# A change to a kernel

A Trainium2 kernel in raw Bass. Each change is traced through the code before it is run; then its result is given, and at the end why.

## The inputs

From the reference program:

~~~python
kernel_name = 'mk_adaln_d1_jaxref_r4_1663d6'
~~~

The reference program's inputs, by name, type and shape:

~~~text
L0_attn_hidden_states: float32 [2, 2048, 512]
L0_attn_in_proj_w: float32 [2048, 512]
L0_attn_conv_w: float32 [1024, 1, 4]
L0_attn_conv_b: float32 [1024]
L0_attn_x_proj_w: float32 [160, 1024]
L0_attn_dt_proj_w: float32 [1024, 128]
L0_attn_dt_proj_b: float32 [1024]
L0_attn_A_log: float32 [1024, 16]
L0_attn_D: float32 [1024]
L0_attn_out_proj_w: float32 [512, 1024]
L0_ffn_factors: float32 [8, 512, 512]
L0_ffn_bias: float32 [512]
L0_c: float32 [2, 512]
L0_wmod: float32 [512, 3072]
~~~

## The kernel

This version passes the check below. Parts that the changes do not touch are left out, as marked.

~~~python
from contextlib import ExitStack
import math
import concourse.bass as bass
from concourse import mybir
F32 = mybir.dt.float32
ALU = mybir.AluOpType
ACT = mybir.ActivationFunctionType
P = 128
BATCH, SEQ, DIM = 2, 2048, 512
E, N, TAPS, RANK_DT = 1024, 16, 4, 128
RANK = 8
EPS = 1e-5
ROWS = 256
LB = ROWS // P
CHUNKS = BATCH * SEQ // ROWS
KD = DIM // P
KE = E // P
PAIRS = KE // 2
UNITS = N * PAIRS
STEPS = UNITS // 2
HALF = E // 2
RING = 4
UB_RING = 8
CONV_B, DT_B, SKIP, A_AT = TAPS, TAPS + 1, TAPS + 2, TAPS + 3
CHAN = A_AT + N
SA, CA, SB, CB = range(4)
STAGED = [0, 1, 2, 5, 3, 4] + list(range(1, RANK))
MODS = 6
A_JOBS, C_JOBS = (8, 9), 7
def wait(eng, sem, value):
    if not (isinstance(value, int) and value <= 0):
        eng.wait_ge(sem, value)
def build(nc, x, win_t, xp_t, dt_t, wo_t, chan, cond_t, wmod, factors, bias, out):
    x_rows = x.rearrange("b (n t p) d -> b n p t d", t=LB, p=P)
# ... lines 35 to 40 left out
    b_dram = nc.dram_tensor("b_scratch", (2, N * ROWS), F32).ap()
    with ExitStack() as ctx:
        def sb(name, shape):
            return ctx.enter_context(nc.sbuf_tensor(name, shape, F32))
        def bank(name):
            return ctx.enter_context(nc.psum_tensor(name, [P, 512], F32))
        def sem(name):
            return ctx.enter_context(nc.semaphore(name))
# ... lines 49 to 53 left out
        ga = sb("ga", [P, BATCH, DIM])
        gb = sb("gb", [P, BATCH, DIM])
# ... lines 56 to 88 left out
        xc = sb("xc", [P, LB, DIM])
        yg = sb("yg", [P, KE, ROWS])
        z2 = pre_z[:, 0:LB * DIM].rearrange("p (t d) -> p t d", t=LB)
# ... lines 92 to 100 left out
        bank_a = [bank(f"bank_a{i}") for i in range(2)]
        bank_c = [bank(f"bank_c{i}") for i in range(2)]
        ub_made, decay_made, scanned, turned = sem("ub_made"), sem("decay_made"), sem("scanned"), sem("turned")
        summed, carried = sem("summed"), sem("carried")
        ub_product, seam_decay, seam_made, seam_zeroed = sem("ub_product"), sem("seam_decay"), sem("seam_made"), sem("seam_zeroed")
        a_full = [sem(f"a_full{i}") for i in range(2)]
        a_free = [sem(f"a_free{i}") for i in range(2)]
        c_full = [sem(f"c_full{i}") for i in range(2)]
        c_free = [sem(f"c_free{i}") for i in range(2)]
        xa_loaded, bn_a, stats_a, norm_a, z_a = sem("xa_loaded"), sem("bn_a"), sem("stats_a"), sem("norm_a"), sem("z_a")
        pre_made, tap_done, tanh_h_made, skip_made = sem("pre_made"), sem("tap_done"), sem("tanh_h_made"), sem("skip_made")
        soft_exp, soft_ln, dt_made, u_made = sem("soft_exp"), sem("soft_ln"), sem("dt_made"), sem("u_made")
        b_stored, h_copied = sem("b_stored"), sem("h_copied")
        b_loaded = [sem(f"b_loaded{i}") for i in range(2)]
        xc_loaded, bn_c, stats_c, norm_c, z_c = sem("xc_loaded"), sem("bn_c"), sem("stats_c"), sem("norm_c"), sem("z_c")
        tanh_g_made, o_scaled, f_scaled, out_stored = sem("tanh_g_made"), sem("o_scaled"), sem("f_scaled"), sem("out_stored")
        small_loaded, win_h_loaded, xp_loaded, late_loaded = sem("small_loaded"), sem("win_h_loaded"), sem("xp_loaded"), sem("late_loaded")
        stage_loaded = [sem(f"stage_loaded{i}") for i in range(2)]
        stage_used = [sem(f"stage_used{i}") for i in range(2)]
        consts_made, rate_exp, cond_tanh, prep = sem("consts_made"), sem("rate_exp"), sem("cond_tanh"), sem("prep")
        bias_scaled = sem("bias_scaled")
        mods_made, rows_abs, rows_sign, rows_made, ident_set = sem("mods_made"), sem("rows_abs"), sem("rows_sign"), sem("rows_made"), sem("ident_set")
        block = ctx.enter_context(nc.Block())
        def rounds(eng, one_round):
            one_round(0, 0, 0, None)
            with eng.Fori(0, CHUNKS // 2 - 1) as i:
                one_round(2 * i + 1, 1, i + 1, i)
                one_round(2 * i + 2, 0, i + 1, i)
            one_round(CHUNKS - 1, 1, None, CHUNKS // 2 - 1)
        @block.sync
        def _(sp):
            def load_stage(j):
                src = wmod_v[STAGED[j]] if j < MODS else fac_v[STAGED[j]]
                if j >= 2:
                    sp.wait_ge(stage_used[j % 2], j // 2)
                if j == 3:
                    sp.wait_ge(a_full[0], A_JOBS[0])
                    sp.wait_ge(a_full[1], A_JOBS[1])
                sp.dma_start(staged[j % 2], src).then_inc(stage_loaded[j % 2], 16)
            def store_b(c, par):
                sp.wait_ge(a_free[1], A_JOBS[1] * c + 4)
                sp.dma_start(b_dram[par].rearrange("(n r) -> n r", n=N), bc_s[0:N, :]).then_inc(b_stored, 16)
            def load_b(c, par, h):
                wait(sp, ub_made, STEPS * (c - 1) + (h + 1) * STEPS // 2)
                sp.wait_ge(b_stored, 16 * c + 16)
                if isinstance(c, int) and c == 0 and h == 1:
                    sp.wait_ge(stage_used[0], 2)
                    sp.wait_ge(stage_used[1], 2)
                n0 = h * N // 2
                src = b_dram[par:par + 1, n0 * ROWS:(n0 + N // 2) * ROWS].to_broadcast([P, N * ROWS // 2])
                sp.dma_start(b_all[:, n0:n0 + N // 2, :].rearrange("p n r -> p (n r)"), src).then_inc(b_loaded[h], 16)
# ... lines 152 to 164 left out
            load_b(0, 0, 0)
            def one_round(c, par, la, lc):
                if la is not None:
                    sp.wait_ge(xa_loaded, 16)
# ... lines 169 to 171 left out
                    else:
                        sp.wait_ge(c_full[0], C_JOBS * (c - 1) + 1)
                    sp.dma_start(xa[:, :, :], x_rows[1 - par, la]).then_inc(xa_loaded, 16)
                if lc is not None:
                    sp.wait_ge(rows_made, 2 * BATCH)
                    wait(sp, out_stored, 16 * (c - 1))
                    sp.dma_start(xc[:, :, :], x_rows[1 - par, lc]).then_inc(xc_loaded, 16)
                if isinstance(c, int) and c == 0:
                    for j in range(2, 5):
                        load_stage(j)
                load_b(c, par, 1)
                if isinstance(c, int) and c == 0:
                    for j in range(5, len(STAGED)):
                        load_stage(j)
                if la is not None:
                    store_b(c + 1, 1 - par)
                    load_b(c + 1, 1 - par, 0)
                if lc is not None:
                    store_out(c - 1, 1 - par, lc)
            def store_out(c, par, lc):
                sp.wait_ge(c_free[0], C_JOBS * c + C_JOBS)
                sp.wait_ge(c_free[1], C_JOBS * c + C_JOBS)
                sp.dma_start(out_rows[par, lc], xc[:, :, :]).then_inc(out_stored, 16)
            rounds(sp, one_round)
            last = CHUNKS - 1
            sp.wait_ge(out_stored, 16 * last)
            sp.dma_start(xc[:, :, :], x_rows[1, CHUNKS // 2 - 1]).then_inc(xc_loaded, 16)
            store_out(last, 1, CHUNKS // 2 - 1)
            sp.wait_ge(out_stored, 16 * CHUNKS)
            sp.wait_ge(b_stored, 16 * CHUNKS)
        @block.gpsimd
        def _(pool):
            pool.memset(ident[:, :], 1.0).then_inc(ident_set, 1)
            pool.wait_ge(ident_set, 1)
            pool.affine_select(out=ident[:, :], in_=ident[:, :], compare_op=ALU.is_equal, fill=0.0, base=0,
                               pattern=[[-1, P]], channel_multiplier=1).then_inc(consts_made, 1)
            for i, value in enumerate((-0.5, EPS, -1.0)):
                last = pool.memset(small[:, i, :], value)
            last.then_inc(ident_set, 1)
            for b in range(BATCH):
                pool.memset(carry[b][:, :, :], 0.0)
                last = pool.memset(hist[b][:, :, :], 0.0)
            last.then_inc(consts_made, 1)
            pool.memset(ones_row[:, :], 1.0).then_inc(consts_made, 1)
            pool.wait_ge(ident_set, 2)
            def norm(c, mv, nrm, stats, chain, used):
                pool.wait_ge(stats, c + 1)
                wait(pool, used, c)
                pool.tensor_tensor(nrm[:, 0, :], mv[:, :, 1], small[:, 1, :], ALU.add).then_inc(chain, 1)
                pool.tensor_tensor(nrm[:, 1, :], mv[:, :, 0], small[:, 2, :], ALU.mult).then_inc(chain, 1)
                pool.wait_ge(chain, 4 * c + 2)
                pool.tensor_tensor(nrm[:, 2, :], nrm[:, 0, :], small[:, 0, :], ALU.pow).then_inc(chain, 1)
                pool.wait_ge(chain, 4 * c + 3)
                pool.tensor_tensor(nrm[:, 3, :], nrm[:, 1, :], nrm[:, 2, :], ALU.mult).then_inc(chain, 1)
            def norm_before(c):
                norm(c, mv_a, nrm_a, stats_a, norm_a, z_a)
            def norm_after(c):
                norm(c, mv_c, nrm_c, stats_c, norm_c, z_c)
            def make_u(c, par, h):
                k = slice(h * KE // 2, (h + 1) * KE // 2)
                pool.wait_ge(dt_made, 2 * c + h + 1)
                pool.tensor_tensor(u[par][:, k, :], dt[par][:, k, :], hc[:, k, :], ALU.mult).then_inc(u_made, 1)
            def make_seam(c, par):
                pool.wait_ge(seam_decay, c + 1)
                wait(pool, carried, STEPS * (c - 1))
                odd = carry[par][:, :, :].rearrange("p n (q j) -> p n q j", j=2)[:, :, :, 1]
                pool.tensor_tensor(seam[par][:, :, :], seam[par][:, :, :], odd, ALU.mult).then_inc(seam_made, 1)
            def make_ub(c, par, s):
                n, q, slot = s // 2, 2 * (s % 2), 2 * s % UB_RING
                if s == 0:
                    pool.wait_ge(u_made, 2 * c + 2)
                if s % (STEPS // 2) == 0:
                    pool.wait_ge(b_loaded[s // (STEPS // 2)], 16 * c + 16)
                wait(pool, scanned, UNITS * c + 2 * s - UB_RING + 2)
                product = ub[:, slot:slot + 2, :, :].rearrange("p g j r -> p (g j) r")
                pool.tensor_tensor(product, u[par][:, 2 * q:2 * q + 4, :],
                                   b_all[:, n:n + 1, :].to_broadcast([P, 4, ROWS]), ALU.mult).then_inc(ub_product, 1)
                if s == 0:
                    make_seam(c, par)
                    pool.wait_ge(seam_made, c + 1)
                pool.wait_ge(ub_product, STEPS * c + s + 1)
                first = ub[:, slot:slot + 2, 1, 0]
                pool.tensor_tensor(first, first, seam[par][:, n, q:q + 2], ALU.add).then_inc(ub_made, 1)
            norm_before(0)
            make_u(0, 0, 0)
            make_u(0, 0, 1)
            def one_round(c, par, la, lc):
                for s in range(STEPS):
                    make_ub(c, par, s)
                    if la is not None:
                        if s == 4:
                            norm_before(c + 1)
                        if s == 31:
                            make_u(c + 1, 1 - par, 0)
                            make_u(c + 1, 1 - par, 1)
                    if lc is not None and s == 21:
                        norm_after(c - 1)
            rounds(pool, one_round)
            norm_after(CHUNKS - 1)
        @block.scalar
        def _(act):
            def decays(c, par, g):
                n, q = g // PAIRS, g % PAIRS
                if g == 0:
                    act.wait_ge(dt_made, 2 * c + 2)
                wait(act, scanned, UNITS * c + g - 1)
                for j in range(2):
                    e = 2 * q + j
                    last = act.activation(decay[g % 2][:, j * ROWS + j:(j + 1) * ROWS], dt[par][:, e, j:], ACT.Exp,
                                          scale=decay_rate[:, e, n:n + 1])
                last.then_inc(decay_made, 1)
            def keep_carry(c, par, s):
                n, eh, slot = s // 2, s % 2, 2 * (s % 2)
                act.wait_ge(scanned, UNITS * c + 2 * s + 2)
                act.activation(carry[par][:, n, 4 * eh:4 * eh + 4].rearrange("p (a j) -> p a j", a=2),
                               state[:, slot:slot + 2, :, ROWS - 1], ACT.Copy).then_inc(carried, 1)
            def normalize(c, nrm, src, dst, chain, done):
                act.wait_ge(chain, 4 * c + 4)
                for t in range(LB):
                    last = act.activation(dst[:, t, :], src[:, t, :], ACT.Identity,
                                          bias=nrm[:, 3, t:t + 1], scale=nrm[:, 2, t:t + 1])
                last.then_inc(done, 1)
            def modulate(src, dst, j, b, shift, scale):
                for i in range(2):
                    k = 2 * j + i
                    last = act.activation(dst[:, k, :], src[:, i * ROWS:(i + 1) * ROWS], ACT.Identity,
                                          bias=mods[:, shift, k, b:b + 1], scale=mods[:, scale, k, b:b + 1])
                return last
            def z_before(c):
                normalize(c, nrm_a, xa, xa, norm_a, z_a)
            def modulate_before(c, par, j):
                act.wait_ge(a_full[j], A_JOBS[j] * c + 1)
                if not isinstance(c, int) or c >= 2:
                    act.wait_ge(c_full[1], C_JOBS * (c - 2) + 2)
                modulate(bank_a[j], hT[par], j, par, SA, CA).then_inc(a_free[j], 1)
            def copy_h(c, par, q):
                i, bk = q % 2, bank_a[q % 2]
                h = bk[:, :].rearrange("p (j r) -> p j r", j=2)
                pair = slice(2 * q, 2 * q + 2)
                act.wait_ge(a_full[i], A_JOBS[i] * c + 2 + q // 2)
                wait(act, tap_done, 6 * (4 * c + q - 1))
                step = 3 * (PAIRS * c + q)
                act.activation(pre[i][:, :, 0:TAPS - 1], hist[par][:, pair, :], ACT.Copy).then_inc(h_copied, 1)
                act.activation(pre[i][:, :, TAPS - 1:], h, ACT.Copy).then_inc(h_copied, 1)
                act.wait_ge(h_copied, step + 1)
                act.activation(hist[par][:, pair, :], h[:, :, ROWS - TAPS + 1:], ACT.Copy).then_inc(h_copied, 1)
                act.wait_ge(h_copied, step + 3)
                for j in range(2):
                    e = 2 * q + j
                    last = act.activation(h[:, j, :], h[:, j, :], ACT.Identity,
                                          bias=conv[:, e, TAPS:TAPS + 1], scale=conv[:, e, TAPS - 1:TAPS])
                last.then_inc(pre_made, 1)
            def tanh_before(c, q):
                act.wait_ge(tap_done, 6 * (4 * c + q + 1))
                if q == 0 and (not isinstance(c, int) or c >= 2):
                    act.wait_ge(c_free[1], C_JOBS * (c - 2) + 2)
                if q:
                    act.wait_ge(a_free[(q - 1) % 2], A_JOBS[(q - 1) % 2] * c + 2 + (q - 1) // 2)
                act.activation(tanh_s[:, :], bank_a[q % 2][:, :], ACT.Tanh).then_inc(tanh_h_made, 1)
            def skip(c, q):
                act.wait_ge(a_free[q % 2], A_JOBS[q % 2] * c + 2 + q // 2)
                if not isinstance(c, int) or c >= 2:
                    act.wait_ge(c_full[1], C_JOBS * (c - 2) + 5)
                if isinstance(c, int) and c == 1:
                    act.wait_ge(stage_used[1], len(STAGED) // 2)
                for e in (2 * q, 2 * q + 1):
                    last = act.activation(yg[:, e, :], hc[:, e, :], ACT.Identity, scale=ch[:, e, SKIP:SKIP + 1])
                last.then_inc(skip_made, 1)
            def copy_dt(c):
                act.wait_ge(a_full[0], A_JOBS[0] * c + 4)
                act.activation(dtr[:, :], bank_a[0][:, 0:ROWS], ACT.Copy).then_inc(a_free[0], 1)
            def copy_b_c(c):
                act.wait_ge(a_full[1], A_JOBS[1] * c + 4)
                wait(act, b_stored, 16 * c)
                act.activation(bc_s[:, :], bank_a[1][0:2 * N, 0:ROWS], ACT.Copy).then_inc(a_free[1], 1)
            def copy_c(c, par):
                act.wait_ge(a_full[1], A_JOBS[1] * c + 7)
                if not isinstance(c, int) or c >= 2:
                    act.wait_ge(summed, STEPS * (c - 1))
                turned_bc = bank_a[1][:, 0:LB * 2 * N].rearrange("p (t n) -> p t n", t=LB)
                act.activation(c_rows[par][:, :, :], turned_bc[:, :, N:], ACT.Copy).then_inc(a_free[1], 1)
            def split_dt(c, par, q):
                act.wait_ge(a_full[q % 2], A_JOBS[q % 2] * c + 5 + q // 2)
                if not isinstance(c, int) or c >= 2:
                    act.wait_ge(ub_made, STEPS * (c - 1))
                for j in range(2):
                    e, src = 2 * q + j, bank_a[q % 2][:, j * ROWS:(j + 1) * ROWS]
                    act.activation(dt[par][:, e, :], src, ACT.Relu, bias=ch[:, e, DT_B:DT_B + 1])
                    last = act.activation(u[par][:, e, :], src, ACT.Abs, bias=ch[:, e, DT_B:DT_B + 1])
                last.then_inc(a_free[q % 2], 1)
            def soft_exps(c, par):
                act.wait_ge(a_free[0], A_JOBS[0] * c + 6)
                act.wait_ge(a_free[1], A_JOBS[1] * c + 6)
                act.activation(u[par][:, :, :], u[par][:, :, :], ACT.Exp, scale=-1.0).then_inc(soft_exp, 1)
            def soft_logs(c, par):
                act.wait_ge(soft_exp, c + 1)
                for h in range(2):
                    k = slice(h * KE // 2, (h + 1) * KE // 2)
                    act.activation(u[par][:, k, :], u[par][:, k, :], ACT.Ln, bias=1.0).then_inc(soft_ln, 1)
            def seam_decays(c, par):
                act.wait_ge(dt_made, 2 * c + 2)
                wait(act, ub_made, STEPS * (c - 1))
                for q in range(PAIRS):
                    e = 2 * q + 1
                    last = act.activation(seam[par][:, :, q], decay_rate[:, e, :], ACT.Exp, scale=dt[par][:, e, 0:1])
                last.then_inc(seam_decay, 1)
            def start_acc(c, par, j):
                t, eh = j // 2, j % 2
                act.wait_ge(a_full[j % 2], A_JOBS[j % 2] * c + 7 + j % 2 + j // 2)
                if isinstance(c, int) and c == 1:
                    act.wait_ge(stage_used[0], (len(STAGED) + 1) // 2)
                act.activation(acc[par][:, t, eh * HALF:(eh + 1) * HALF], bank_a[j % 2][:, :],
                               ACT.Copy).then_inc(a_free[j % 2], 1)
            def tanh_gate(c, q):
                act.wait_ge(c_full[q % 2], C_JOBS * c + q // 2 + 1)
                if q == 0:
                    prepared = min(c + 1, CHUNKS - 1) if isinstance(c, int) else c + 1
                    act.wait_ge(b_stored, 16 * (prepared + 1))
                    act.wait_ge(a_full[1], A_JOBS[1] * prepared + 7)
                if q:
                    act.wait_ge(c_free[(q - 1) % 2], C_JOBS * c + (q - 1) // 2 + 1)
                act.activation(tanh_s[:, :], bank_c[q % 2][:, :], ACT.Tanh, scale=0.5).then_inc(tanh_g_made, 1)
            def z_after(c):
                if not isinstance(c, int) or c + 2 < CHUNKS:
                    act.wait_ge(tap_done, 6 * PAIRS * (c + 3))
                normalize(c, nrm_c, xc, z2, norm_c, z_c)
            def modulate_after(c, par, j):
                act.wait_ge(c_full[j], C_JOBS * c + 6)
                if j == 0 and not (isinstance(c, int) and c >= CHUNKS - 2):
                    act.wait_ge(a_full[0], A_JOBS[0] * (c + 2) + 1)
                    act.wait_ge(a_full[1], A_JOBS[1] * (c + 2) + 1)
                modulate(bank_c[j], h2T, j, par, SB, CB).then_inc(c_free[j], 1)
            def rows_absolute(i):
                act.wait_ge(stage_used[i], 2)
                wait(act, rows_made, BATCH * i)
                for b in range(BATCH):
                    last = act.activation(xc[:, b, :], bank_c[b][:, :], ACT.Abs)
                last.then_inc(rows_abs, 1)
# ... lines 410 to 436 left out
            def one_round(c, par, la, lc):
                first = isinstance(c, int) and c == 0
                for s in range(STEPS):
                    decays(c, par, 2 * s)
                    decays(c, par, 2 * s + 1)
                    if s:
                        keep_carry(c, par, s - 1)
                    elif not first:
                        keep_carry(c - 1, 1 - par, STEPS - 1)
                    if first and s in (2, 5):
                        rows_absolute(s // 3)
                    if la is not None:
                        if s == 3:
                            z_before(c + 1)
                        if s == 5:
                            modulate_before(c + 1, 1 - par, 0)
                            modulate_before(c + 1, 1 - par, 1)
                        if s in (8, 10, 13, 15):
                            copy_h(c + 1, 1 - par, {8: 0, 10: 1, 13: 2, 15: 3}[s])
                        if s in (9, 11, 14, 16):
                            tanh_before(c + 1, {9: 0, 11: 1, 14: 2, 16: 3}[s])
                        if s == 18:
                            skip(c + 1, 0)
                            skip(c + 1, 1)
                        if s == 19:
                            copy_dt(c + 1)
                        if s == 20:
                            copy_b_c(c + 1)
                            skip(c + 1, 2)
                            skip(c + 1, 3)
                        if 22 <= s <= 25:
                            split_dt(c + 1, 1 - par, s - 22)
                        if s == 26:
                            soft_exps(c + 1, 1 - par)
                        if s == 27:
                            copy_c(c + 1, 1 - par)
                            start_acc(c + 1, 1 - par, 0)
                            soft_logs(c + 1, 1 - par)
                        if s == 29:
                            start_acc(c + 1, 1 - par, 1)
                            start_acc(c + 1, 1 - par, 2)
                        if s == 31:
                            start_acc(c + 1, 1 - par, 3)
                            seam_decays(c + 1, 1 - par)
                    if lc is not None:
                        if s in (0, 2, 4):
                            tanh_gate(c - 1, {0: 1, 2: 2, 4: 3}[s])
# ... lines 484 to 499 left out
        def _(pe):
            def turn_states(c, g):
                s, q = g // 2, g % 2
                pe.wait_ge(scanned, UNITS * c + g + 1)
                if q == 0:
                    wait(pe, summed, STEPS * c + s)
                for j in range(2):
                    for t in range(LB):
                        at = (2 * q + j) * P
                        last = pe.transpose(turn[t][:, at:at + P], state[:, g % RING, j, t * P:(t + 1) * P], ident[:, :])
                last.then_inc(turned, 1)
            def turn_x(c, j):
                pe.wait_ge(z_a, c + 1)
                wait(pe, a_free[j], A_JOBS[j] * c)
                for i in range(2):
                    for t in range(LB):
                        k = 2 * j + i
                        last = pe.transpose(bank_a[j][:, i * ROWS + t * P:i * ROWS + (t + 1) * P],
                                            xa[:, t, k * P:(k + 1) * P], ident[:, :])
                last.then_inc(a_full[j], 1)
            def project_in(dst, full, hTc, m0, q, j):
                m = m0 + 2 * q + j
                for k in range(KD):
                    last = pe.matmul(dst[:, j * ROWS:(j + 1) * ROWS], win[:, k, m * P:(m + 1) * P], hTc[:, k, :],
                                     start=(k == 0), stop=(k == KD - 1))
                if j == 1:
                    last.then_inc(full, 1)
            def project_h(c, par, q, j):
                if j == 0:
                    pe.wait_ge(a_free[q % 2], A_JOBS[q % 2] * c + 1 + q // 2)
                    if q == 0:
                        pe.wait_ge(a_free[1], A_JOBS[1] * c + 1)
                project_in(bank_a[q % 2], a_full[q % 2], hT[par], 0, q, j)
            def project_dt(c, q):
                if q == 0:
                    pe.wait_ge(a_free[0], A_JOBS[0] * c + 3)
                    pe.wait_ge(a_free[1], A_JOBS[1] * c + 2)
                if q == PAIRS - 1:
                    pe.wait_ge(a_free[1], A_JOBS[1] * c + 3)
                for k in (2 * q, 2 * q + 1):
                    last = pe.matmul(bank_a[0][:, 0:ROWS], xp[:, k, 0:RANK_DT], hc[:, k, :], start=(k == 0), stop=(k == KE - 1))
                if q == PAIRS - 1:
                    last.then_inc(a_full[0], 1)
            def project_b_c(c, q):
                for k in (2 * q, 2 * q + 1):
                    last = pe.matmul(bank_a[1][0:2 * N, 0:ROWS], xp[:, k, RANK_DT:], hc[:, k, :],
                                     start=(k == 0), stop=(k == KE - 1))
                if q == PAIRS - 1:
                    last.then_inc(a_full[1], 1)
            def turn_b_c(c):
                for t in range(LB):
                    last = pe.transpose(bank_a[1][:, t * 2 * N:(t + 1) * 2 * N], bc_s[:, t * P:(t + 1) * P],
                                        ident[0:2 * N, 0:2 * N])
                last.then_inc(a_full[1], 1)
            def expand_dt(c, q):
                pe.wait_ge(a_free[q % 2], A_JOBS[q % 2] * c + 4 + q // 2)
                for j in range(2):
                    m = 2 * q + j
                    last = pe.matmul(bank_a[q % 2][:, j * ROWS:(j + 1) * ROWS], dtw[:, m * P:(m + 1) * P], dtr[:, :],
                                     start=True, stop=True)
                last.then_inc(a_full[q % 2], 1)
            def turn_skip(c, j):
                t, eh = j // 2, j % 2
                if j == 0:
                    pe.wait_ge(a_free[1], A_JOBS[1] * c + 6)
                pe.wait_ge(skip_made, PAIRS * c + 2 * eh + 2)
                pe.wait_ge(a_free[j % 2], A_JOBS[j % 2] * c + 6 + j % 2 + j // 2)
                for i in range(4):
                    last = pe.transpose(bank_a[j % 2][:, i * P:(i + 1) * P], yg[:, 4 * eh + i, t * P:(t + 1) * P],
                                        ident[:, :])
                last.then_inc(a_full[j % 2], 1)
            def project_gate(c, par, q, j):
                if j == 0:
                    wait(pe, c_free[q % 2], C_JOBS * c + q // 2)
                project_in(bank_c[q % 2], c_full[q % 2], hT[par], KE, q, j)
            def turn_sums(c, par, q):
                if q == 0:
                    pe.wait_ge(summed, STEPS * (c + 1))
                pe.wait_ge(c_free[q % 2], C_JOBS * c + 2 + q // 2)
                for j in range(2):
                    for t in range(LB):
                        m = 2 * q + j
                        last = pe.transpose(bank_c[q % 2][:, j * ROWS + t * P:j * ROWS + (t + 1) * P],
                                            acc[par][:, t, m * P:(m + 1) * P], ident[:, :])
                last.then_inc(c_full[q % 2], 1)
            def project_out(c, t, q):
                if q == 0:
                    pe.wait_ge(c_free[t], C_JOBS * c + 4)
                pe.wait_ge(c_free[q % 2], C_JOBS * c + 3 + q // 2)
                for k in (2 * q, 2 * q + 1):
                    last = pe.matmul(bank_c[t][:, :], yg[:, k, t * P:(t + 1) * P], wo[:, k, :],
                                     start=(k == 0), stop=(k == KE - 1))
                if q == PAIRS - 1:
                    last.then_inc(c_full[t], 1)
            def turn_z(c, j):
                pe.wait_ge(z_c, c + 1)
                pe.wait_ge(c_free[j], C_JOBS * c + 5)
                for i in range(2):
                    for t in range(LB):
                        k = 2 * j + i
                        last = pe.transpose(bank_c[j][:, i * ROWS + t * P:i * ROWS + (t + 1) * P],
                                            z2[:, t, k * P:(k + 1) * P], ident[:, :])
                last.then_inc(c_full[j], 1)
            def ffn_bias(c, t):
                pe.wait_ge(c_free[0], C_JOBS * c + 6)
                pe.wait_ge(c_free[1], C_JOBS * c + 6)
                pe.matmul(bank_c[t][:, :], ones_row[:, :], bias_row[:, :], start=True, stop=False)
            def project_ffn(c, t, ks):
                for k in ks:
                    last = pe.matmul(bank_c[t][:, :], h2T[:, k, t * P:(t + 1) * P], ffn[:, k, :],
                                     start=False, stop=(k == KD - 1))
                if k == KD - 1:
                    last.then_inc(c_full[t], 1)
            def mod_columns(j):
                pe.wait_ge(stage_loaded[j % 2], 16 * (j // 2 + 1))
# ... lines 615 to 655 left out
            def one_round(c, par, la, lc):
                first = isinstance(c, int) and c == 0
                for s in range(STEPS):
# ... lines 659 to 689 left out
                            turn_b_c(c + 1)
                        if s == 27:
                            turn_skip(c + 1, 1)
                            turn_skip(c + 1, 2)
                        if s == 29:
                            turn_skip(c + 1, 3)
                    if lc is not None:
                        if 0 <= s <= 2:
                            project_gate(c - 1, 1 - par, (s + 5) // 2, (s + 1) % 2)
                        if s == 3:
                            turn_sums(c - 1, 1 - par, 0)
                        if s == 5:
                            turn_sums(c - 1, 1 - par, 1)
                            turn_sums(c - 1, 1 - par, 2)
                        if s == 7:
                            turn_sums(c - 1, 1 - par, 3)
                    if la is not None and 5 <= s <= 8:
                        project_h(c + 1, 1 - par, (s - 5) // 2, (s - 5) % 2)
                    if lc is not None:
                        if 8 <= s <= 10:
                            project_out(c - 1, 0, s - 8)
                        if s == 13:
                            project_out(c - 1, 0, 3)
                        if s in (14, 15):
                            project_out(c - 1, 1, s - 14)
# ... lines 715 to 725 left out
                            project_ffn(c - 1, 0, (1, 2))
                        if s == 23:
                            project_ffn(c - 1, 0, (3,))
                            ffn_bias(c - 1, 1)
                            project_ffn(c - 1, 1, (0,))
                        if s == 24:
                            project_ffn(c - 1, 1, (1, 2))
                        if s == 25:
                            project_ffn(c - 1, 1, (3,))
                    if s in (26, 27, 29, 30):
                        project_gate(c, par, (s - 26) // 3, {26: 0, 27: 1, 29: 0, 30: 1}[s])
                    if s == 31:
                        project_gate(c, par, 2, 0)
                    if la is not None and s == 19:
                        expand_dt(c + 1, 0)
            rounds(pe, one_round)
            last = CHUNKS - 1
            project_gate(last, 1, 2, 1)
            project_gate(last, 1, 3, 0)
            project_gate(last, 1, 3, 1)
            for q in range(PAIRS):
                turn_sums(last, 1, q)
            for t in range(LB):
                for q in range(PAIRS):
                    project_out(last, t, q)
            turn_z(last, 0)
# ... lines 752 to 756 left out
        def _(dve):
            def scan(c, par, g):
                n, q = g // PAIRS, g % PAIRS
                dve.wait_ge(decay_made, UNITS * c + g + 1)
                if g % 2 == 0:
                    dve.wait_ge(ub_made, STEPS * c + g // 2 + 1)
                wait(dve, turned, UNITS * c + g - RING + 1)
                wait(dve, carried, STEPS * c + (g - RING) // 2 + 1)
                dve.tensor_tensor_scan(state[:, g % RING, :, :].rearrange("p j r -> p (j r)"), decay[g % 2][:, :],
                                       ub[:, g % UB_RING, :, :].rearrange("p j r -> p (j r)"),
                                       carry[par][:, n, 2 * q:2 * q + 1], ALU.mult, ALU.add).then_inc(scanned, 1)
            def add_states(c, par, s):
                n, eh = s // 2, s % 2
# ... lines 770 to 779 left out
            def stats(c, src, stat, bn, used):
                wait(dve, used, 4 * c)
                for t in range(LB):
                    last = dve.bn_stats(stat[:, t, :], src[:, t, :])
                last.then_inc(bn, 1)
            def means(stat, mv, done):
                for t in range(LB):
                    last = dve.bn_aggr(mv[:, t, :], stat[:, t, :])
                last.then_inc(done, 1)
            def stats_before(c):
                dve.wait_ge(xa_loaded, 16 * c + 16)
                stats(c, xa, stat_a, bn_a, norm_a)
            def taps(c, q):
                bk = bank_a[q % 2]
                dve.wait_ge(pre_made, PAIRS * c + q + 1)
                for k in range(TAPS - 1):
                    for j in range(2):
                        e, part = 2 * q + j, bk[:, j * ROWS:(j + 1) * ROWS]
                        if k:
                            dve.wait_ge(tap_done, 6 * (4 * c + q) + 2 * (k - 1) + j + 1)
                        dve.scalar_tensor_tensor(out=part, in0=pre[q % 2][:, j, k:k + ROWS], scalar=conv[:, e, k:k + 1],
                                                 in1=part, op0=ALU.mult, op1=ALU.add).then_inc(tap_done, 1)
            def silu_before(c, q):
                dve.wait_ge(tanh_h_made, PAIRS * c + q + 1)
                if q == 0:
                    wait(dve, u_made, 2 * c)
                    wait(dve, skip_made, PAIRS * c)
                dve.scalar_tensor_tensor(out=hc[:, 2 * q:2 * q + 2, :].rearrange("p k r -> p (k r)"), in0=tanh_s[:, :],
                                         scalar=1.0, in1=bank_a[q % 2][:, :], op0=ALU.add,
                                         op1=ALU.mult).then_inc(a_free[q % 2], 1)
            def add_dt(c, par, h):
                k = slice(h * KE // 2, (h + 1) * KE // 2)
                dve.wait_ge(soft_ln, 2 * c + h + 1)
                dve.tensor_tensor(dt[par][:, k, :], dt[par][:, k, :], u[par][:, k, :], ALU.add).then_inc(dt_made, 1)
            def silu_gate(c, q):
                if q == 0:
                    done = min(c + 2, CHUNKS) if isinstance(c, int) else c + 2
                    dve.wait_ge(a_full[0], A_JOBS[0] * done)
                    dve.wait_ge(a_full[1], A_JOBS[1] * done)
                dve.wait_ge(tanh_g_made, PAIRS * c + q + 1)
                dve.scalar_tensor_tensor(out=yg[:, 2 * q:2 * q + 2, :].rearrange("p k r -> p (k r)"), in0=tanh_s[:, :],
                                         scalar=1.0, in1=bank_c[q % 2][:, :], op0=ALU.add,
                                         op1=ALU.mult).then_inc(c_free[q % 2], 1)
            def gate_sums(c, q):
                dve.wait_ge(c_full[q % 2], C_JOBS * c + 3 + q // 2)
                part = yg[:, 2 * q:2 * q + 2, :].rearrange("p k r -> p (k r)")
                dve.tensor_tensor(part, bank_c[q % 2][:, :], part, ALU.mult).then_inc(c_free[q % 2], 1)
            def residual(c, t, job, gates, par, chain):
                dve.wait_ge(c_full[t], C_JOBS * c + job)
                dve.tensor_tensor(bank_c[t][:, :], bank_c[t][:, :], gates[:, par, :], ALU.mult).then_inc(chain, 1)
                dve.wait_ge(chain, LB * c + t + 1)
                dve.tensor_tensor(xc[:, t, :], bank_c[t][:, :], xc[:, t, :], ALU.add).then_inc(c_free[t], 1)
            def residual_mixer(c, par, t):
                if t == 0:
                    dve.wait_ge(xc_loaded, 16 * c + 16)
                residual(c, t, 5, ga, par, o_scaled)
            def stats_after(c):
                dve.wait_ge(c_free[0], C_JOBS * c + 5)
                dve.wait_ge(c_free[1], C_JOBS * c + 5)
                stats(c, xc, stat_c, bn_c, norm_c)
            def residual_ffn(c, par, t):
                residual(c, t, 7, gb, par, f_scaled)
            def copy_mods(j, kind):
                dve.wait_ge(stage_used[j % 2], j // 2 + 1)
                dst = mods[:, kind, :, :].rearrange("p k b -> p (k b)")
                one = 1.0 if kind in (CA, CB) else 0.0
                dve.tensor_scalar(dst, bank_c[0][:, 0:KD * BATCH], one, None, ALU.add).then_inc(mods_made, 1)
            def clamp_rows(i, gates, factor):
                dve.wait_ge(rows_abs, i + 1)
                for b in range(BATCH):
                    n = 2 * BATCH * i + 2 * b
                    g = gates[:, b, :]
                    dve.tensor_scalar(g, bank_c[b][:, :], 0.0, 2.0 * factor, ALU.is_ge, ALU.mult).then_inc(rows_sign, 1)
                    dve.wait_ge(rows_sign, n + 1)
                    dve.tensor_scalar(g, g, -factor, None, ALU.add).then_inc(rows_sign, 1)
                    dve.wait_ge(rows_sign, n + 2)
                    dve.scalar_tensor_tensor(out=g, in0=xc[:, b, :], scalar=0.25, in1=g, op0=ALU.max,
                                             op1=ALU.mult).then_inc(rows_made, 1)
            def add_factor(j):
                dve.wait_ge(stage_loaded[j % 2], 16 * (j // 2 + 1))
                if j > MODS:
                    dve.wait_ge(stage_used[(j - 1) % 2], (j - 1) // 2 + 1)
                dve.tensor_tensor(ffn[:, :, :], ffn[:, :, :], staged[j % 2], ALU.add).then_inc(stage_used[j % 2], 1)
            dve.wait_ge(cond_tanh, 1)
            dve.scalar_tensor_tensor(out=cond_s[:, :, :], in0=cond_s[:, :, :], scalar=1.0, in1=cond[:, :, :],
                                     op0=ALU.add, op1=ALU.mult).then_inc(prep, 1)
            dve.wait_ge(prep, 1)
            dve.tensor_scalar(cond_h[:, :, :], cond_s[:, :, :], 0.5, None, ALU.mult).then_inc(prep, 1)
            dve.tensor_scalar(conv[:, :, :], ch[:, :, 0:TAPS + 1], 0.5, None, ALU.mult).then_inc(prep, 1)
            stats_before(0)
            dve.wait_ge(bn_a, 1)
# ... lines 871 to 875 left out
            dve.wait_ge(rate_exp, 1)
            dve.tensor_scalar(decay_rate[:, :, :], decay_rate[:, :, :], -1.0, None, ALU.mult).then_inc(prep, 1)
            for i in range(2):
                last = dve.memset(decay[i][:, ROWS:ROWS + 1], 0.0)
# ... lines 880 to 888 left out
            def one_round(c, par, la, lc):
                first = isinstance(c, int) and c == 0
                for s in range(STEPS):
# ... lines 892 to 901 left out
                    if s:
                        add_states(c, par, s - 1)
                    elif not first:
                        add_states(c - 1, 1 - par, STEPS - 1)
                    if first:
                        if s in (2, 5):
                            clamp_rows(s // 3, *[(ga, 0.5), (gb, RANK ** -0.5)][s // 3])
                        if s in (7, 8):
                            copy_mods(s - 3, (SB, CB)[s - 7])
                        if MODS + 3 <= s < MODS + 2 + RANK:
                            add_factor(s - 3)
                        if s == MODS + 2 + RANK:
                            dve.wait_ge(late_loaded, 64)
                            dve.tensor_scalar(bias_row[:, :], bias_row[:, :], math.sqrt(RANK), None,
                                              ALU.mult).then_inc(bias_scaled, 1)
                    if lc is not None:
                        if s in (0, 2, 4):
                            silu_gate(c - 1, {0: 1, 2: 2, 4: 3}[s])
                        if s == 4:
                            gate_sums(c - 1, 0)
                        if s == 6:
                            gate_sums(c - 1, 1)
                            gate_sums(c - 1, 2)
                        if s == 8:
                            gate_sums(c - 1, 3)
                        if s in (15, 17):
                            residual_mixer(c - 1, 1 - par, s // 17)
                        if s == 17:
                            stats_after(c - 1)
                        if s in (25, 26):
                            residual_ffn(c - 1, 1 - par, s - 25)
                    if la is not None:
                        if s == 1:
                            stats_before(c + 1)
                        if s in (8, 10, 13, 15):
                            taps(c + 1, {8: 0, 10: 1, 13: 2, 15: 3}[s])
                        if s in (9, 11, 14, 16):
                            silu_before(c + 1, {9: 0, 11: 1, 14: 2, 16: 3}[s])
                        if s == 28:
                            add_dt(c + 1, 1 - par, 0)
# ... lines 942 to 944 left out
            rounds(dve, one_round)
            last = CHUNKS - 1
            add_states(last, 1, STEPS - 1)
            for q in range(1, PAIRS):
                silu_gate(last, q)
            for q in range(PAIRS):
                gate_sums(last, q)
            residual_mixer(last, 1, 0)
            residual_mixer(last, 1, 1)
            stats_after(last)
            dve.wait_ge(bn_c, CHUNKS)
            means(stat_c, mv_c, stats_c)
            residual_ffn(last, 1, 0)
            residual_ffn(last, 1, 1)
def kernel(**inputs):
    import numpy as np
    import concourse.bacc as bacc
    from concourse.bass_utils import run_bass_kernel_spmd
    def tiles(a):
        a = np.asarray(a)
        return a.reshape(a.shape[0] // P, P, -1).transpose(1, 0, 2)
    at = {k.removeprefix("L0_"): np.asarray(v) for k, v in inputs.items()}
    chan = np.concatenate([tiles(at[k]) for k in ("attn_conv_w", "attn_conv_b", "attn_dt_proj_b", "attn_D", "attn_A_log")], axis=2)
    arrays = {
        "x": at["attn_hidden_states"], "win_t": at["attn_in_proj_w"].T, "xp_t": at["attn_x_proj_w"].T,
        "dt_t": at["attn_dt_proj_w"].T, "wo_t": at["attn_out_proj_w"].T, "chan": chan,
        "cond_t": tiles(at["c"].T), "wmod": at["wmod"], "factors": at["ffn_factors"], "bias": at["ffn_bias"],
    }
    arrays = {k: np.ascontiguousarray(v) for k, v in arrays.items()}
    nc = bacc.Bacc("TRN2", target_bir_lowering=False, num_devices=1)
    args = [nc.dram_tensor(k, v.shape, mybir.dt.from_np(v.dtype), kind="ExternalInput").ap() for k, v in arrays.items()]
    out = nc.dram_tensor("out", (BATCH, SEQ, DIM), F32, kind="ExternalOutput").ap()
    build(nc, *args, out)
    r = run_bass_kernel_spmd(nc, [arrays], core_ids=[0])
    return r.results[0]["out"]
~~~

## The check

Each version is built for the chip and then run in the instruction-level simulator with its race detector on. The run must end, and the outputs must be finite and agree with the reference within bounds. A version can fail by a data race, a semaphore race, a deadlock, NaN or inf, wrong values, a read of memory that it has not written, or a refusal by the build. The simulator fills memory that was never written with NaN and refuses most reads of bytes that still belong to an earlier tile.

## Change 1, to the kernel above

~~~diff
--- before.py
+++ after.py
@@ -109,11 +109,12 @@
         c_free = [sem(f"c_free{i}") for i in range(2)]
         xa_loaded, bn_a, stats_a, norm_a, z_a = sem("xa_loaded"), sem("bn_a"), sem("stats_a"), sem("norm_a"), sem("z_a")
         pre_made, tap_done, tanh_h_made, skip_made = sem("pre_made"), sem("tap_done"), sem("tanh_h_made"), sem("skip_made")
+        pair_read = sem("pair_read")
         soft_exp, soft_ln, dt_made, u_made = sem("soft_exp"), sem("soft_ln"), sem("dt_made"), sem("u_made")
         b_stored, h_copied = sem("b_stored"), sem("h_copied")
         b_loaded = [sem(f"b_loaded{i}") for i in range(2)]
         xc_loaded, bn_c, stats_c, norm_c, z_c = sem("xc_loaded"), sem("bn_c"), sem("stats_c"), sem("norm_c"), sem("z_c")
-        tanh_g_made, o_scaled, f_scaled, out_stored = sem("tanh_g_made"), sem("o_scaled"), sem("f_scaled"), sem("out_stored")
+        tanh_g_made, o_scaled, result_made, out_stored = sem("tanh_g_made"), sem("o_scaled"), sem("result_made"), sem("out_stored")
         small_loaded, win_h_loaded, xp_loaded, late_loaded = sem("small_loaded"), sem("win_h_loaded"), sem("xp_loaded"), sem("late_loaded")
         stage_loaded = [sem(f"stage_loaded{i}") for i in range(2)]
         stage_used = [sem(f"stage_used{i}") for i in range(2)]
@@ -189,8 +190,7 @@
                 if lc is not None:
                     store_out(c - 1, 1 - par, lc)
             def store_out(c, par, lc):
-                sp.wait_ge(c_free[0], C_JOBS * c + C_JOBS)
-                sp.wait_ge(c_free[1], C_JOBS * c + C_JOBS)
+                sp.wait_ge(result_made, c + 1)
                 sp.dma_start(out_rows[par, lc], xc[:, :, :]).then_inc(out_stored, 16)
             rounds(sp, one_round)
             last = CHUNKS - 1
@@ -227,6 +227,10 @@
                 norm(c, mv_a, nrm_a, stats_a, norm_a, z_a)
             def norm_after(c):
                 norm(c, mv_c, nrm_c, stats_c, norm_c, z_c)
+            def add_ffn(c):
+                pool.wait_ge(c_free[0], C_JOBS * (c + 1))
+                pool.wait_ge(c_free[1], C_JOBS * (c + 1))
+                pool.tensor_tensor(xc[:, :, :], xc[:, :, :], z2[:, :, :], ALU.add).then_inc(result_made, 1)
             def make_u(c, par, h):
                 k = slice(h * KE // 2, (h + 1) * KE // 2)
                 pool.wait_ge(dt_made, 2 * c + h + 1)
@@ -266,8 +270,11 @@
                             make_u(c + 1, 1 - par, 1)
                     if lc is not None and s == 21:
                         norm_after(c - 1)
+                    if lc is not None and s == 29:
+                        add_ffn(c - 1)
             rounds(pool, one_round)
             norm_after(CHUNKS - 1)
+            add_ffn(CHUNKS - 1)
         @block.scalar
         def _(act):
             def decays(c, par, g):
@@ -309,6 +316,8 @@
                 h = bk[:, :].rearrange("p (j r) -> p j r", j=2)
                 pair = slice(2 * q, 2 * q + 2)
                 act.wait_ge(a_full[i], A_JOBS[i] * c + 2 + q // 2)
+                if not isinstance(c, int) or c >= 3:
+                    act.wait_ge(result_made, c - 2)
                 wait(act, tap_done, 6 * (4 * c + q - 1))
                 step = 3 * (PAIRS * c + q)
                 act.activation(pre[i][:, :, 0:TAPS - 1], hist[par][:, pair, :], ACT.Copy).then_inc(h_copied, 1)
@@ -331,7 +340,10 @@
             def skip(c, q):
                 act.wait_ge(a_free[q % 2], A_JOBS[q % 2] * c + 2 + q // 2)
                 if not isinstance(c, int) or c >= 2:
-                    act.wait_ge(c_full[1], C_JOBS * (c - 2) + 5)
+                    if q < PAIRS - 1:
+                        act.wait_ge(pair_read, (PAIRS - 1) * (c - 2) + q + 1)
+                    else:
+                        act.wait_ge(c_full[1], C_JOBS * (c - 2) + 5)
                 if isinstance(c, int) and c == 1:
                     act.wait_ge(stage_used[1], len(STAGED) // 2)
                 for e in (2 * q, 2 * q + 1):
@@ -455,15 +467,13 @@
                             copy_h(c + 1, 1 - par, {8: 0, 10: 1, 13: 2, 15: 3}[s])
                         if s in (9, 11, 14, 16):
                             tanh_before(c + 1, {9: 0, 11: 1, 14: 2, 16: 3}[s])
-                        if s == 18:
-                            skip(c + 1, 0)
-                            skip(c + 1, 1)
+                        if s in (17, 18):
+                            skip(c + 1, 2 * (s - 17))
+                            skip(c + 1, 2 * (s - 17) + 1)
                         if s == 19:
                             copy_dt(c + 1)
                         if s == 20:
                             copy_b_c(c + 1)
-                            skip(c + 1, 2)
-                            skip(c + 1, 3)
                         if 22 <= s <= 25:
                             split_dt(c + 1, 1 - par, s - 22)
                         if s == 26:
@@ -589,6 +599,8 @@
                 for k in (2 * q, 2 * q + 1):
                     last = pe.matmul(bank_c[t][:, :], yg[:, k, t * P:(t + 1) * P], wo[:, k, :],
                                      start=(k == 0), stop=(k == KE - 1))
+                if t == LB - 1 and q < PAIRS - 1:
+                    last.then_inc(pair_read, 1)
                 if q == PAIRS - 1:
                     last.then_inc(c_full[t], 1)
             def turn_z(c, j):
@@ -696,13 +708,8 @@
                     if lc is not None:
                         if 0 <= s <= 2:
                             project_gate(c - 1, 1 - par, (s + 5) // 2, (s + 1) % 2)
-                        if s == 3:
-                            turn_sums(c - 1, 1 - par, 0)
-                        if s == 5:
-                            turn_sums(c - 1, 1 - par, 1)
-                            turn_sums(c - 1, 1 - par, 2)
-                        if s == 7:
-                            turn_sums(c - 1, 1 - par, 3)
+                        if 4 <= s <= 7:
+                            turn_sums(c - 1, 1 - par, s - 4)
                     if la is not None and 5 <= s <= 8:
                         project_h(c + 1, 1 - par, (s - 5) // 2, (s - 5) % 2)
                     if lc is not None:
@@ -732,8 +739,8 @@
                             project_ffn(c - 1, 1, (1, 2))
                         if s == 25:
                             project_ffn(c - 1, 1, (3,))
-                    if s in (26, 27, 29, 30):
-                        project_gate(c, par, (s - 26) // 3, {26: 0, 27: 1, 29: 0, 30: 1}[s])
+                    if s in (26, 27, 28, 30):
+                        project_gate(c, par, s // 28, {26: 0, 27: 1, 28: 0, 30: 1}[s])
                     if s == 31:
                         project_gate(c, par, 2, 0)
                     if la is not None and s == 19:
@@ -824,21 +831,20 @@
                 dve.wait_ge(c_full[q % 2], C_JOBS * c + 3 + q // 2)
                 part = yg[:, 2 * q:2 * q + 2, :].rearrange("p k r -> p (k r)")
                 dve.tensor_tensor(part, bank_c[q % 2][:, :], part, ALU.mult).then_inc(c_free[q % 2], 1)
-            def residual(c, t, job, gates, par, chain):
-                dve.wait_ge(c_full[t], C_JOBS * c + job)
-                dve.tensor_tensor(bank_c[t][:, :], bank_c[t][:, :], gates[:, par, :], ALU.mult).then_inc(chain, 1)
-                dve.wait_ge(chain, LB * c + t + 1)
-                dve.tensor_tensor(xc[:, t, :], bank_c[t][:, :], xc[:, t, :], ALU.add).then_inc(c_free[t], 1)
             def residual_mixer(c, par, t):
                 if t == 0:
                     dve.wait_ge(xc_loaded, 16 * c + 16)
-                residual(c, t, 5, ga, par, o_scaled)
+                dve.wait_ge(c_full[t], C_JOBS * c + 5)
+                dve.tensor_tensor(bank_c[t][:, :], bank_c[t][:, :], ga[:, par, :], ALU.mult).then_inc(o_scaled, 1)
+                dve.wait_ge(o_scaled, LB * c + t + 1)
+                dve.tensor_tensor(xc[:, t, :], bank_c[t][:, :], xc[:, t, :], ALU.add).then_inc(c_free[t], 1)
             def stats_after(c):
                 dve.wait_ge(c_free[0], C_JOBS * c + 5)
                 dve.wait_ge(c_free[1], C_JOBS * c + 5)
                 stats(c, xc, stat_c, bn_c, norm_c)
-            def residual_ffn(c, par, t):
-                residual(c, t, 7, gb, par, f_scaled)
+            def scale_ffn(c, par, t):
+                dve.wait_ge(c_full[t], C_JOBS * c + 7)
+                dve.tensor_tensor(z2[:, t, :], bank_c[t][:, :], gb[:, par, :], ALU.mult).then_inc(c_free[t], 1)
             def copy_mods(j, kind):
                 dve.wait_ge(stage_used[j % 2], j // 2 + 1)
                 dst = mods[:, kind, :, :].rearrange("p k b -> p (k b)")
@@ -917,19 +923,14 @@
                     if lc is not None:
                         if s in (0, 2, 4):
                             silu_gate(c - 1, {0: 1, 2: 2, 4: 3}[s])
-                        if s == 4:
-                            gate_sums(c - 1, 0)
-                        if s == 6:
-                            gate_sums(c - 1, 1)
-                            gate_sums(c - 1, 2)
-                        if s == 8:
-                            gate_sums(c - 1, 3)
+                        if 5 <= s <= 8:
+                            gate_sums(c - 1, s - 5)
                         if s in (15, 17):
                             residual_mixer(c - 1, 1 - par, s // 17)
                         if s == 17:
                             stats_after(c - 1)
                         if s in (25, 26):
-                            residual_ffn(c - 1, 1 - par, s - 25)
+                            scale_ffn(c - 1, 1 - par, s - 25)
                     if la is not None:
                         if s == 1:
                             stats_before(c + 1)
@@ -954,8 +955,8 @@
             stats_after(last)
             dve.wait_ge(bn_c, CHUNKS)
             means(stat_c, mv_c, stats_c)
-            residual_ffn(last, 1, 0)
-            residual_ffn(last, 1, 1)
+            scale_ffn(last, 1, 0)
+            scale_ffn(last, 1, 1)
 def kernel(**inputs):
     import numpy as np
     import concourse.bacc as bacc
~~~

### Trace

**1. The hunks.**
- Semaphores: `pair_read` is new, and `f_scaled` becomes `result_made`.
- SP `store_out`: two `c_free` waits become `result_made >= c + 1`.
- Pool: new `add_ffn` computes xc = xc + z2, at s=29 and after the rounds.
- ACT `copy_h`: new wait on `result_made`.
- ACT `skip`: pairs 0..2 wait on `pair_read`; calls move to s=17 and 18.
- PE `project_out`: increments `pair_read` for t=1, q=0..2.
- PE `turn_sums`: s=4..7, one each. PE `project_gate(c,·,1,0)`: s=29 becomes 28.
- DVE: `residual` is inlined for the mixer; `scale_ffn` writes z2 from bank_c and gb; `gate_sums` moves to s=5..8.

**2. Semaphore counts.** Does removing the second residual instruction change `c_free`? Each bank still gets silu (2), gate_sums (2), mixer (1), modulate_after (1) and scale_ffn (1), which is 7 = `C_JOBS`. Only Pool raises `result_made`, once per chunk, to 16. `pair_read` rises 3 times per chunk, to 48, from PE alone. Nothing clears either, and one extra semaphore is small beside the 256 on the core, of which some are reserved.

**3. Store of xc.** `store_out(c)` waits `result_made >= c+1`, so `add_ffn(c)` is complete. For c=0 the value is 1; for c=15 it is 16, from the trailing `add_ffn(CHUNKS - 1)`. The reload waits `out_stored >= 16*(c-1)` in a round, and 16*15 at the tail, so no new load meets the addition or the store.

**4. Operands of `add_ffn`.** It waits both `c_free >= 7*(c+1)`; for chunk 0 that is 7, raised by `scale_ffn(0, ·, t)`. Those instructions write z2[:, t, :] for both t, so all 1024 columns exist. The earlier xc writer, the mixer add, is `c_free` 5 on each bank, and `stats_after` waits both. The xc readers, bn_stats and ACT `normalize`, precede z_c, turn_z, modulate_after and ffn_bias, hence `c_full` 7. The operands are SBUF float32 [128, 2, 512], legal for GpSimd, which could not have read bank_c.

**5. z2 shares `pre_z`; can `scale_ffn` overwrite live data?** z2 is the first 1024 columns. The `pre` allocation is left out, so assume `pre` lies there, as the tap_done wait in `z_after` suggests. In round c, `z_after(c-1)` waits `tap_done >= 24*(c+2)`, so taps of chunk c+1 have read. `scale_ffn(c-1)` waits `c_full` 7, reached through turn_z (reading z2), modulate_after (`c_full` 6) and `ffn_bias` (both `c_free` 6). All turn_z reads and the ACT write therefore come first. The write after read is closed by semaphores.

**6. Can the next `copy_h` overwrite z2 before Pool reads it?** `copy_h(C)` waits `result_made >= C-2`, meaning chunks 0..C-3 are added.
- Round 1 writes chunk 2: the value is 0 and no z2 product has been made before it.
- Round 2, chunk 3: the value is 1, `add_ffn(0)`, whose z2 was written in round 1.
- Round 14, chunk 15: the value is 13, `add_ffn(12)`.
The z2 of chunk C-2 is produced later in the same round, after taps of chunk C. In the loop C is 2i+2 or 2i+3, so the value is never negative.

**7. Can `z_after` overwrite z2 too early, with its tap wait skipped for chunks 14 and 15?** `z_after(14)` needs norm_c for chunk 14, which needs stats, the mixer and xc_loaded for chunk 14. That load waits `out_stored` for chunk 13, and that store waits `result_made >= 14`, hence `add_ffn(13)`. Chunk 15 follows the same chain through 16*15. This rests on semaphores rather than on Pool queue order.

**8. `skip` and yg.** `skip(2, 0)` waits `pair_read >= 1`, `skip(2, 2)` waits 3, and `skip(2, 3)` waits `c_full[1] >= 5`. `skip(15, 1)` waits 3*13+2 = 41, chunk 13's second pair. Does t=1 imply that t=0 has read the pair? `project_out(c,0,·)` precedes it on PE, and the Trainium skill's tensor-engine page states that MATMULs start and complete in program order. The calls for t=1, q=2,3 are in left-out lines 715 to 725; the old `skip(c+1,0)` at s=18 already waited for their result. Could `gate_sums` still be writing yg? `project_out(c,1,0)` waits `c_free[1] >= 7c+4`, and t=0's first wait is `c_free[0] >= 7c+4`, so all four gate_sums are complete.

**9. acc after the weaker skip wait.** `start_acc(c+1, ·, 0)` can now follow only pairs 0 and 1. Its buffer was read by `turn_sums(c-1)`, and step 8's two waits of 4 already imply that all turn_sums are complete. In round 0, `skip(1,0)` still waits `stage_used[1] >= 6`, raised by j=11 at DVE s=14, before ACT s=17.

**10. Deadlock in the moved PE and DVE work.** turn_sums 0 at PE s=4 needs silu_gate 2 (DVE s=2); number 1 at s=5 needs silu_gate 3 (s=4). Number 2 at s=6 needs gate_sums 0 (s=5), itself fed by turn_sums 0. Number 3 at s=7 needs gate_sums 1 (s=6), fed by number 1. gate_sums 2 and 3 at s=7 and 8 need PE s=6 and 7. Each printed wait points to an earlier position. `add_states` is partly left out, but its call position is unchanged.

**11. Moved gate projection and skips.** {26,27,28,30} with `s // 28` gives q=0,0,1,1 and j=0,1,0,1. At s=28 bank_c[1] needs `c_free[1] >= 7c`, from `scale_ffn` t=1 at DVE s=26, whose matmul ends at PE s=25. This also keeps PE off a bank that DVE reads. skip 2 and 3 at s=18 need silu_before 2 and 3 (DVE s=14 and 16); `a_free[1]` then reads 9C+3, as asked. `copy_dt` still follows at s=19.

**12. Deadlock through Pool and SP.** Pool at s=29 waits for DVE s=26. That DVE work needs ub through s=26, made before the wait. SP issues `load_b(c+1, ·, 0)` before `store_out(c-1)`, so Pool's next round has its first half of b. ACT's `result_made` wait at s=8 refers to the previous round's s=29. No cycle appears.

**13. `scale_ffn` operands and the tail.** One PSUM input, one SBUF input and SBUF output are legal on DVE. gb is complete before the xc load, which waits `rows_made`. The tail runs `scale_ffn(15)` on DVE and `add_ffn(15)` on Pool, waiting 112 on each bank, and SP stores last.

**14. Weighing.** No printed line leaves a fault. The riskiest new access is Pool's late read of z2 in memory that `copy_h` reuses; `act.wait_ge(result_made, c - 2)` closes it, and the store-then-load chain closes it against `z_after`. The remaining doubt is in the left-out round lines. The forecast is a pass.

Verdict before the run: it passes the check (chance of passing: 90 in 100).

### Result

The version passed the check.

## Why change 1 passed

A near version failed with a data race:

~~~text
PsumBankConflict: PSUM bank conflict (core 0): PE WRITE(bank_c0) and the earlier DVE READ(bank_c0) both use PSUM bank 6, partitions 0-31, and nothing orders them: the earlier instruction is DVE instruction #222 and engine PE is only synchronized with DVE instructions through #221.
[cut]
~~~

From that version to this one:

~~~diff
--- before.py
+++ after.py
@@ -741,5 +741,5 @@
                             project_ffn(c - 1, 1, (3,))
                     if s in (26, 27, 28, 30):
-                        project_gate(c, par, (s - 26) // 2, {26: 0, 27: 1, 28: 0, 30: 1}[s])
+                        project_gate(c, par, s // 28, {26: 0, 27: 1, 28: 0, 30: 1}[s])
                     if s == 31:
                         project_gate(c, par, 2, 0)
~~~

The easiest place to break is the one PE call moved from s=29 to s=28. `project_gate` waits on `c_free` only `if j == 0`; the j=1 half relies on its own pair's j=0 call. The line `project_gate(c, par, s // 28, {26: 0, 27: 1, 28: 0, 30: 1}[s])` gives q=0,0,1,1 with j=0,1,0,1, so s=30 writes `bank_c[1]`, whose wait was made at s=28.

The near version's `(s - 26) // 2` gives 0,0,1,2. At s=30 it runs q=2, j=1: a write to `bank_c[0]` with no wait, before the j=0 call at s=31 that would wait `c_free[0]`. The message names exactly that bank, with PE synchronized with DVE only through #221, so nothing orders the write after the read by #222. That read is likely `silu_gate(c, 0)`, whose call is left out. The rule comes from the code and the message; the Trainium skill's PSUM page adds that two engines must not touch one bank and quadrant at once.

The other new risk, z2 in the memory of `pre_z`, is held by `act.wait_ge(result_made, c - 2)` and by the store-then-load chain on xc.

On a chip. No chip run of this version is shown, and a pass in the simulator leaves that open.

The trace in hindsight. The forecast was right. Step 11 decided the place that broke the near version: it recounted q=0,0,1,1. It did not state that a j=1 call carries no wait of its own.

One step has false words. Step 9: "can now follow only pairs 0 and 1". On ACT, `start_acc(c + 1, 1 - par, 0)` stands at s=27, after all four skips at s=17 and 18, so it also follows pair 3's wait on `c_full[1]`. The conclusion stands.

Step 5 assumed the left-out `pre` allocation, and step 8 left-out `project_out` calls. The pass settles the doubt about the left-out round lines for the simulator only.

To carry over. When a table of (q, j) calls is re-timed and only the j=0 half waits for the bank, evaluate the index expression at every listed step and check that each j=1 call follows the j=0 call of the same q.
